# A change to a kernel

A Trainium2 kernel in Tile. Each change is traced through the code before it is run; then its result is given, and at the end why.

## The reference

~~~python
import numpy as np
import jax
import jax.numpy as jnp
def _softmax(x, axis=-1):
    return jax.nn.softmax(x, axis=axis)
def _gelu(x):
    return jax.nn.gelu(x, approximate=True)
def _silu(x):
    return jax.nn.silu(x)
def _sigmoid(x):
    return jax.nn.sigmoid(x)
def _layernorm(x, axis=-1, eps=1e-05):
    m = jnp.mean(x, axis=axis, keepdims=True)
    v = jnp.var(x, axis=axis, keepdims=True)
    return (x - m) / jnp.sqrt(v + eps)
def _scatter_add(tgt, idx, src, axis=0):
    return tgt.at[idx].add(src)
def _segment_sum(src, seg, n):
    return jax.ops.segment_sum(src, seg, n)
kernel_name = 'mk_gnn_ffn_d1_gnn_r8_ff7541'
def setup_inputs(seed: int=0):
    np.random.seed(seed)
    _w = jnp.asarray
    def _rec_inputs():
        import jax
        import jax.numpy as jnp
        _gk = jax.random.key(seed)
        x = -8.776e-05 + 1 * jax.random.normal(jax.random.fold_in(_gk, 1), (1250, 512), jnp.float32)
        _s = jax.random.randint(jax.random.fold_in(_gk, 2), (20000,), 0, 1250, jnp.int32)
        _d = jax.random.randint(jax.random.fold_in(_gk, 3), (20000,), 0, 1250, jnp.int32)
        _loop = jnp.arange(1250, dtype=jnp.int32)
        src = jnp.concatenate([_s, _d, _loop])
        dst = jnp.concatenate([_d, _s, _loop])
        _o = jnp.argsort(dst, stable=True)
        src = src[_o]
        dst = dst[_o]
        return (x, src, dst)
    x, src, dst = _rec_inputs()
    def _L0_gnn_setup():
        import jax, jax.numpy as jnp
        import numpy as np
        N, E, D = (1250, 20000, 512)
        def _graph_conv_max(x, src, dst, W_rel, b, W_root):
            agg = jax.ops.segment_max(x[src], dst, num_segments=N)
            agg = jnp.where(jnp.isfinite(agg), agg, 0.0)
            return agg @ W_rel.T + b + x @ W_root.T
        key = jax.random.key(seed)
        ks = jax.random.split(key, 8)
        x = jax.random.normal(ks[0], (N, D), dtype=jnp.float32)
        edge_index = jax.random.randint(ks[1], (2, E), 0, N, dtype=jnp.int64)
        s = 1.0 / np.sqrt(D)
        W1_rel = jax.random.uniform(ks[2], (D, D), jnp.float32, -s, s)
        b1 = jax.random.uniform(ks[3], (D,), jnp.float32, -s, s)
        W1_root = jax.random.uniform(ks[4], (D, D), jnp.float32, -s, s)
        W2_rel = jax.random.uniform(ks[5], (D, D), jnp.float32, -s, s)
        b2 = jax.random.uniform(ks[6], (D,), jnp.float32, -s, s)
        W2_root = jax.random.uniform(ks[7], (D, D), jnp.float32, -s, s)
        return {'x': x, 'edge_index': edge_index, 'W1_rel': W1_rel, 'b1': b1, 'W1_root': W1_root, 'W2_rel': W2_rel, 'b2': b2, 'W2_root': W2_root}
    _L0_gnn_all = _L0_gnn_setup()
    _L0_gnn_in = {k: v for k, v in _L0_gnn_all.items() if k in ('W1_rel', 'b1', 'W1_root', 'W2_rel', 'b2', 'W2_root')}
    del _L0_gnn_all
    def _L0_ffn_setup():
        import jax, jax.numpy as jnp
        import numpy as np
        B, T, D = (4, 1024, 512)
        E, F, CAP = (8, 256, 512)
        key = jax.random.key(seed)
        ks = jax.random.split(key, 6)
        s = 0.02
        return {'x': jax.random.normal(ks[0], (B, T, D), dtype=jnp.float32), 'Wr': jax.random.normal(ks[1], (D, E), dtype=jnp.float32) * s, 'W1': jax.random.normal(ks[2], (E, D, F), dtype=jnp.float32) * s, 'b1': jax.random.normal(ks[3], (E, F), dtype=jnp.float32) * s, 'W2': jax.random.normal(ks[4], (E, F, D), dtype=jnp.float32) * s, 'b2': jax.random.normal(ks[5], (E, D), dtype=jnp.float32) * s}
    _L0_ffn_all = _L0_ffn_setup()
    _L0_ffn_in = {k: v for k, v in _L0_ffn_all.items() if k in ('Wr', 'W1', 'b1', 'W2', 'b2')}
    del _L0_ffn_all
    return {'x': x, 'src': src, 'dst': dst, 'L0_gnn_W1_rel': _L0_gnn_in['W1_rel'], 'L0_gnn_b1': _L0_gnn_in['b1'], 'L0_gnn_W1_root': _L0_gnn_in['W1_root'], 'L0_gnn_W2_rel': _L0_gnn_in['W2_rel'], 'L0_gnn_b2': _L0_gnn_in['b2'], 'L0_gnn_W2_root': _L0_gnn_in['W2_root'], 'L0_ffn_Wr': _L0_ffn_in['Wr'], 'L0_ffn_W1': _L0_ffn_in['W1'], 'L0_ffn_b1': _L0_ffn_in['b1'], 'L0_ffn_W2': _L0_ffn_in['W2'], 'L0_ffn_b2': _L0_ffn_in['b2']}
def reference(x, src, dst, L0_gnn_W1_rel, L0_gnn_b1, L0_gnn_W1_root, L0_gnn_W2_rel, L0_gnn_b2, L0_gnn_W2_root, L0_ffn_Wr, L0_ffn_W1, L0_ffn_b1, L0_ffn_W2, L0_ffn_b2):
    import jax
    import jax.numpy as jnp
    def _L0_gnn_ref(x, edge_index, W1_rel, b1, W1_root, W2_rel, b2, W2_root):
        import jax, jax.numpy as jnp
        import numpy as np
        N, E, D = (1250, 20000, 512)
        def _graph_conv_max(x, src, dst, W_rel, b, W_root):
            agg = jax.ops.segment_max(x[src], dst, num_segments=N)
            agg = jnp.where(jnp.isfinite(agg), agg, 0.0)
            return agg @ W_rel.T + b + x @ W_root.T
        src, dst = (edge_index[0], edge_index[1])
        h = jax.nn.relu(_graph_conv_max(x, src, dst, W1_rel, b1, W1_root))
        h = jax.nn.relu(_graph_conv_max(h, src, dst, W2_rel, b2, W2_root))
        return h
    def _L0_ffn_ref(x, Wr, W1, b1, W2, b2):
        import jax, jax.numpy as jnp
        import numpy as np
        B, T, D = (4, 1024, 512)
        E, F, CAP = (8, 256, 512)
        Bb, Tt, Dd = x.shape
        N = Bb * Tt
        C = min(CAP, N)
        x_flat = x.reshape(N, Dd)
        logits = x_flat @ Wr
        probs = jax.nn.softmax(logits, axis=0)
        vals, idx = jax.lax.top_k(probs.T, C)
        selected = x_flat[idx]
        h = jax.nn.gelu(jnp.einsum('ecd,edf->ecf', selected, W1) + b1[:, None, :], approximate=False)
        out_e = jnp.einsum('ecf,efd->ecd', h, W2) + b2[:, None, :]
        weighted = vals[..., None] * out_e
        output = jnp.zeros_like(x_flat).at[idx.reshape(-1)].add(weighted.reshape(-1, Dd))
        return output.reshape(Bb, Tt, Dd)
    edge_index = jnp.stack([src, dst])
    x = x + _L0_gnn_ref(_layernorm(x, axis=-1), edge_index, L0_gnn_W1_rel, L0_gnn_b1, L0_gnn_W1_root, L0_gnn_W2_rel, L0_gnn_b2, L0_gnn_W2_root)
    x = x + _L0_ffn_ref(_layernorm(x, axis=-1)[None], L0_ffn_Wr, L0_ffn_W1, L0_ffn_b1, L0_ffn_W2, L0_ffn_b2)[0]
    return x
_drawn_inputs = setup_inputs
def setup_inputs(seed=0):
    import zlib
    import numpy as np
    out = dict(_drawn_inputs(seed))
    spreads = {}
    factors = {'L0_gnn_b1': 6.703,
     'L0_gnn_b2': 3.95,
     'L0_ffn_Wr': 8.0,
     'L0_ffn_W1': 8.0,
     'L0_ffn_b1': 64.0,
     'L0_ffn_W2': 8.0,
     'L0_ffn_b2': 64.0}
    for name, (base, spread) in spreads.items():
        noise = np.random.default_rng([zlib.crc32(name.encode()), seed]).standard_normal(out[name].shape)
        drawn = base * np.exp(spread * noise) if base else spread * noise
        out[name] = jnp.asarray(drawn.astype(out[name].dtype))
    for name, factor in factors.items():
        out[name] = (out[name] * factor).astype(out[name].dtype)
    return out
~~~

## The kernel

This version passes the check below. Parts that the changes do not touch are left out, as marked.

~~~python
from contextlib import ExitStack
import concourse.bass as bass
import concourse.tile as tile
from concourse import mybir
from concourse.bass import ds
from concourse.masks import make_identity
from concourse._compat import with_exitstack
F32 = mybir.dt.float32
I32 = mybir.dt.int32
BF16 = mybir.dt.bfloat16
AF = mybir.ActivationFunctionType
ALU = mybir.AluOpType
AX = mybir.AxisListType
PSUM = bass.MemoryType.PSUM
DRAM = bass.MemoryType.DRAM
P = 128
# ... lines 17 to 19 left out
    def __init__(self, tc, engine):
        self.tc, self.engine = tc, engine
# ... lines 22 to 28 left out
def fast_gnn(tc, ctx, sh, io, y_d):
# ... lines 30 to 32 left out
    TN, NT = sh["TN"], len(sh["rows"])
    N, D = x.shape
    KC = D // P
    LE = src.shape[1]
    NE = P * LE
    EPS = 1e-5
    BN, NB, BR = TN, NT, TN + 1
    C = NB * BR
    R = 2
    NR = NB * R
    K0 = 7
    LINES = 6
    TB = 3
    CAPS = (34, 15, 12, 11, 9, 8, 7, 5, 4, 2)
    W = 64
    NBIN = 40
    G = 4
    FRW = max(w for w in range(64, 200) if NE % w == 0)
    NF = NE // FRW
    dram = ctx.enter_context(tc.tile_pool(name="fdram", bufs=1, space=DRAM))
    keep = ctx.enter_context(tc.tile_pool(name="fkeep", bufs=1))
    dve, act, pe, pool, sp = (InOrder(tc, e) for e in (nc.vector, nc.scalar, nc.tensor, nc.gpsimd, nc.sync))
    key_d = dram.tile([1, NE + W], F32, name="key_d")
    table_d = [dram.tile([C + 2, D], F32, name=f"table{i}_d") for i in range(2)]
# ... lines 57 to 59 left out
    late_d = dram.tile([N, D], F32, name="ovf_d")
    acc = keep.tile([P, NT, D], F32, name="acc")
    ohs = keep.tile([P, NT, NR * TN], BF16, name="ohs")
    yT = ohs.rearrange("p t n -> p (t n)")[:, :2 * KC * N].bitcast(F32).rearrange("p (c n) -> p c n", c=KC)
    xh = keep.tile([P, NT, 3, D], BF16, name="xh")
    flag_i = keep.tile([1, 1], I32, name="flag_i")
    gctx = ctx.enter_context(ExitStack())
    gw = gctx.enter_context(tc.tile_pool(name="gw", bufs=1))
    gk = gctx.enter_context(tc.tile_pool(name="gwork", bufs=2))
    hp = gctx.enter_context(tc.tile_pool(name="hist", bufs=4))
    small = gctx.enter_context(tc.tile_pool(name="small", bufs=3))
    ps_t = gctx.enter_context(tc.tile_pool(name="ps_t", bufs=2, space=PSUM))
    ps_m = gctx.enter_context(tc.tile_pool(name="ps_m", bufs=2, space=PSUM))
    ps_q = gctx.enter_context(tc.tile_pool(name="ps_q", bufs=2, space=PSUM))
# ... lines 74 to 78 left out
    scratch = hp.tile([P, G * D], F32, name="hb")
# ... lines 80 to 86 left out
    for k, (t0, t1) in enumerate(((0, 3), (3, 6), (6, NT))):
# ... lines 88 to 92 left out
    taken = [0]
# ... lines 94 to 106 left out
    slot_i = gw.tile([P, NT], I32, name="slot_i")
    nat_i = gw.tile([P, NT, K0], I32, name="nat_i")
    for whole in (q_i, first_i, slot_i, nat_i):
# ... lines 110 to 123 left out
    after = borrowed(TN)
# ... lines 125 to 147 left out
    negrow = gk.tile([P, D], F32, name="line", bufs=LINES)[0:1, :]
    pool.memset(negrow, NEGT)
    zerorow = gk.tile([P, D], F32, name="line", bufs=LINES)[0:1, :]
    pool.memset(zerorow, 0.0)
    negh = gk.tile([P, D], F32, name="line", bufs=LINES)[0:1, :].bitcast(BF16)
# ... lines 153 to 155 left out
    for k in range(3):
        part = negh[:, :D] if k == 0 else negh[:, D:]
        sp.dma_start(xh[BN:BR, :, k, :], part.unsqueeze(1).to_broadcast([1, NT, D]))
    for tab in table_d:
        sp.dma_start(tab[:C, :].rearrange("(b r) d -> r b d", r=BR)[BN:BR],
                          negrow[:, :].unsqueeze(1).to_broadcast([1, NT, D]))
        sp.dma_start(tab[C:C + 1, :], negrow)
# ... lines 163 to 169 stand in the diff
        weights[layer][:2] = wroot, brow
    def load_rel(layer):
        wrel = gw.tile([P, KC, D], F32, name="wrel", bufs=1)
        sp.dma_start(wrel, io[f"w{layer + 1}_rel_t"].rearrange("(c p) n -> p c n", p=P))
        weights[layer][2] = wrel
    load_root(0)
    def stored(dest, rows):
        for p0, p1 in SPLIT:
            sp.dma_start(dest[p0:p1, :], rows[p0:p1])
    fr_f = gw.tile([1, NF], F32, name="fr_f")
    dve.tensor_copy(fr_f, fr_i)
    pfr = ps_m.tile([P, D], F32, name="pm")
# ... lines 182 to 194 left out
    found = hp.tile([P, G * D], F32, name="hb").bitcast(I32)[:, :NT * FRW].rearrange(
        "p (t j) -> p t j", j=FRW)
# ... lines 197 to 226 left out
    def parts(t, row, r1):
        act.copy(xh[:TN, t, 0, :], row)
        yield
        dve.tensor_sub(r1, row, xh[:TN, t, 0, :])
        act.copy(xh[:TN, t, 1, :], r1)
        yield
        dve.tensor_sub(xh[:TN, t, 2, :], r1, xh[:TN, t, 1, :])
        yield
    def parts_by_pe(t, row):
        act.copy(xh[:TN, t, 0, :], row)
        yield
        for k in (1, 2):
            pm = ps_m.tile([P, D], F32, name="pm")
# ... lines 240 to 244 left out
    def turned(rows, dest):
        pt = ps_t.tile([P, KC, P], F32, name="pt")
        for c in range(KC):
            pe.transpose(pt[:, c, :TN], rows[:, c * P:(c + 1) * P], ident[:TN, :TN])
        act.copy(dest, pt[:, :, :TN])
    rows_ahead = {}
    def fetch_row(layer, t):
        if t < NT:
            rows_ahead[t] = row = gk.tile([P, D], F32, name="ahead", bufs=4)
            sp.dma_start(row[:TN], table_d[layer][t * BR:t * BR + TN, :])
    ahead = {}
    def fetch_root(layer, t):
        if t < NT:
            ahead[t] = rl = gk.tile([P, D], F32, name="ahead", bufs=4)
            sp.dma_start(rl[:TN], root_d[layer][t * TN:(t + 1) * TN, :])
# ... lines 260 to 270 stand in the diff
        yield
        for c in range(KC):
            pe.matmul(pm[:TN], hT[:, c, :], wr[:, c, :], start=False, stop=(c == KC - 1))
            yield
        rt = gk.tile([P, D], F32, name="line", bufs=LINES)
        act.copy(rt[:TN], pm[:TN])
        sp.dma_start(root_d[layer][t * TN:(t + 1) * TN, :], rt[:TN])
# ... lines 278 to 299 left out
    first = gw.tile([P, NT], F32, name="first")
# ... lines 301 to 307 left out
    pnx = ps_m.tile([P, D], F32, name="pm")
# ... lines 309 to 315 left out
    over = gw.tile([P, NT], F32, name="over")
# ... lines 317 to 319 left out
    left = gw.tile([P, NT], F32, name="left")
# ... lines 321 to 326 left out
        cand = hp.tile([P, G * D], F32, name="hb")[:, :NB * TB * W].rearrange(
            "p (b t w) -> p b t w", t=TB, w=W)
# ... lines 329 to 351 left out
        for t, _ in lts:
# ... lines 353 to 372 left out
    def onehots(t):
        ob = ohs[:BR, t, :]
        dve.tensor_scalar(ob, ob, iota_p[:BR], None, op0=ALU.is_equal)
    def gathers(rows):
        hb = hp.tile([P, G * D], F32, name="hb").rearrange("p (g d) -> p g d", g=G)
        for k, (table, *idx) in enumerate(rows):
            table, idx = (table, idx[0]) if len(idx) == 1 else (table_d[table], late_i[idx[0]][:, idx[1]:idx[1] + 1])
            pool.indirect_dma_start(
                out=hb[:, k, :], out_offset=None, in_=table[:, :],
                in_offset=bass.IndirectOffsetOnAxis(ap=idx, axis=0))
        return hb, len(rows)
    def wide():
        return gk.tile([P, 2, D], F32, name="wide", bufs=2)
    def merged(hb_g, aw, fresh):
        hb, g = hb_g
        if g == 4 and fresh:
            dve.tensor_max(aw[:TN], hb[:TN, 0:2, :], hb[:TN, 2:4, :])
            return
        assert not fresh
        if g == 4:
            dve.tensor_max(hb[:TN, 0:2, :], hb[:TN, 0:2, :], hb[:TN, 2:4, :])
        if g == 3:
            dve.tensor_max(hb[:TN, 0, :], hb[:TN, 0, :], hb[:TN, 2, :])
        if g == 1:
            dve.tensor_max(aw[:TN, 0, :], aw[:TN, 0, :], hb[:TN, 0, :])
        else:
            dve.tensor_max(aw[:TN], aw[:TN], hb[:TN, 0:2, :])
    def folded(aw, into):
        dve.tensor_max(into, aw[:TN, 0, :], aw[:TN, 1, :])
    def grouped(rows):
        return [rows[j:j + G] for j in range(0, len(rows), G)]
    def own(layer, t):
# ... lines 405 to 411 stand in the diff
    def own_early(t):
        aw = wide()
        for k, hb_g in enumerate(early[t]):
            merged(hb_g, aw, k == 0)
        folded(aw, acc[:TN, t, :])
    def fetch_early(t):
        early.append([gathers(rows) for rows in grouped(own(0, t))])
    for t0 in range(0, NT, TB):
        listed(t0, min(t0 + TB, NT))
        for t in range(4 * (t0 // TB), min(4 * (t0 // TB) + 4, NT), 2):
# ... lines 422 to 437 left out
    ptot = ps_m.tile([P, D], F32, name="pm")
    pe.matmul(ptot[:TN, :NBIN], ones_b[:TN, :], cum[:TN, NT, :], start=True, stop=True)
    pos = ps_m.tile([P, D], F32, name="pm")
# ... lines 441 to 450 left out
    at = borrowed(NT, NBIN)
# ... lines 452 to 494 left out
    def block_steps(with_own):
        for t in range(NT):
            for b in range(NB):
                pq = ps_q.tile([P, R, D], F32, name="pq")
                for r in range(R):
                    oh = ohs[:BR, t, (b * R + r) * TN:(b * R + r + 1) * TN]
                    for k in range(3):
                        pe.matmul(pq[:TN, r, :], oh, xh[:BR, b, k, :], start=(k == 0), stop=(k == 2))
                yield
                if b == 0:
                    acc2 = gk.tile([P, R, D], F32, name="acc2", bufs=2)
                    act.copy(acc2[:TN], pq[:TN])
                else:
                    dve.tensor_max(acc2[:TN], acc2[:TN], pq[:TN])
                if b == NB - 1:
                    if t in with_own:
                        folded(acc2, acc2[:TN, 0, :])
                        dve.tensor_max(acc[:TN, t, :], acc[:TN, t, :], acc2[:TN, 0, :])
                    else:
# ... lines 514 to 542 stand in the diff
                    lists.add(k)
# ... lines 544 to 551 stand in the diff
                dve.tensor_max(aw[:TN, 0, :], hb_g[0][:TN, 0, :], hb_g[0][:TN, 1, :])
                assert len(rows) == 2
                whole(aw, False)
                continue
# ... lines 556 to 576 stand in the diff
            ao = aw[:, 0, :]
            if both:
                ao = gk.tile([P, D], F32, name="line", bufs=LINES)
                folded(aw, ao[:TN])
            stored(late_d[i * TN:(i + 1) * TN, :], ao)
        for i in range(NT):
            parts_ = [[(layer, i, k) for k in range(CAPS[i])][j:j + G] for j in range(0, CAPS[i], G)]
            for k, rows in enumerate(parts_):
                whole = (lambda aw, both, i=i: kept(aw, both, i)) if k + 1 == len(parts_) else None
                groups.append((rows, i, k == 0, whole))
        return groups
    def conv(layer, t, agT):
        pm = ps_m.tile([P, D], F32, name="pm")
        for c in range(KC):
# ... lines 591 to 609 stand in the diff
        inverted(t, t + 1)
        yn = gk.tile([P, D], F32, name="line", bufs=LINES)
        normed(t, yn[:TN])
        stored(y_d[t * TN:(t + 1) * TN, :], yn)
# ... lines 614 to 699 stand in the diff
def general_gnn(tc, ctx, sh, io, y_d):
    nc = tc.nc
    x, src, dst = io["x"], io["src"], io["dst"]
    ident, ones_row, ones_col = sh["ident"], sh["ones_row"], sh["ones_col"]
    TN, rows = sh["TN"], sh["rows"]
    NT = len(rows)
    N, D = x.shape
    KC = D // P
    NP = NT * P
    LE = src.shape[1]
    NE = P * LE
    EPS = 1e-5
    G = 4
    keep = ctx.enter_context(tc.tile_pool(name="keep", bufs=1))
    dram = ctx.enter_context(tc.tile_pool(name="dram", bufs=1, space=DRAM))
    xs = keep.tile([P, NT, D], F32, name="xs")
    yT = keep.tile([P, KC, N], F32, name="yT")
    gctx = ctx.enter_context(ExitStack())
    keep = gctx.enter_context(tc.tile_pool(name="wkeep", bufs=1))
# ... lines 719 to 743 left out
    with tc.tile_pool(name="srt", bufs=1) as sp, tc.tile_pool(name="srt2", bufs=2) as sp2, \
            tc.tile_pool(name="srt_ps", bufs=1, space=PSUM) as pp:
# ... lines 746 to 806 left out
            at = sp2.tile([P, NP], F32, name="at")
# ... lines 808 to 819 left out
    with tc.tile_pool(name="seg", bufs=1) as sp, tc.tile_pool(name="seg2", bufs=2) as sp2, \
            tc.tile_pool(name="seg_ps", bufs=2, space=PSUM) as pp:
# ... lines 822 to 839 left out
        first = sp.tile([P, P], F32, name="first")
# ... lines 841 to 867 left out
            row = sp2.tile([P, LE], F32, name="row")
# ... lines 869 to 878 left out
    ps_m = gctx.enter_context(tc.tile_pool(name="gps_m", bufs=3, space=PSUM))
# ... lines 880 to 896 left out
    with tc.tile_pool(name="ggw", bufs=1) as gw, tc.tile_pool(name="ggwork", bufs=2) as gk, \
            tc.tile_pool(name="ghist", bufs=7) as hp:
# ... lines 899 to 908 left out
        def root_part(layer, t):
            wroot, brow, _ = weights[layer]
            r = rows[t]
            pm = ps_m.tile([P, D], F32, name="pm")
            for c in range(KC):
                nc.tensor.matmul(pm[:r], yT[:, c, t * P:t * P + r], wroot[:, c, :],
                                 start=(c == 0), stop=False)
            nc.tensor.matmul(pm[:r], ones_row[:, :r], brow, start=False, stop=True)
            nc.scalar.copy(rootp[:r, t, :], pm[:r])
        def walk(layer, table):
            hd = hist_d[layer]
            prev = None
            for j0 in range(0, LE, G):
                g = min(G, LE - j0)
                hb = hp.tile([P, G, D], F32, name="hb")
# ... lines 924 to 956 left out
        def conv(layer, t):
            flat = hist_d[layer].rearrange("p j d -> (p j) d")
            r = rows[t]
            ag = gk.tile([P, D], F32, name="ag", bufs=3)
            nc.gpsimd.indirect_dma_start(
                out=ag[:, :], out_offset=None, in_=flat,
                in_offset=bass.IndirectOffsetOnAxis(ap=end_i[:, t:t + 1], axis=0))
            nc.vector.tensor_scalar_mul(ag, ag, has[:, t:t + 1])
            agT = gk.tile([P, KC, P], F32, name="agT")
            transposed(t, ag, agT[:, :, :r])
            pm = ps_m.tile([P, D], F32, name="pm")
            for c in range(KC):
                nc.tensor.matmul(pm[:r], agT[:, c, :r], weights[layer][2][:, c, :],
                                 start=(c == 0), stop=(c == KC - 1))
            hs = gk.tile([P, D], F32, name="hs", bufs=3)
            nc.vector.tensor_add(hs[:r], pm[:r], rootp[:r, t, :])
            return hs
# ... lines 974 to 992 left out
        for t in range(NT):
# ... lines 994 to 997 left out
            yn = gk.tile([P, D], F32, name="xn", bufs=3)
            normalized(t, yn)
            nc.sync.dma_start(y_d[t * P:t * P + r, :], yn[:r])
            transposed(t, yn, yT[:, :, t * P:t * P + r])
    gctx.close()
    return xs, yT
DENSE = 1
SHIFTS = (26, 22, 18, 14, 10, 6, 2, 0)
def pinned(tc):
# ... lines 1007 to 1013 stand in the diff
        self.KC, self.FC = KC, FC = D // P, F // P
        TN, rows = sh["TN"], sh["rows"]
        NT, N = len(rows), sum(rows)
        self.R = R = P // E
        CC = min(512, N) // P
        self.taken = 0
        def take(n, dtype=F32, of=spare):
            words = n if dtype in (F32, I32) else (n + 1) // 2
            part = of[:, self.taken:self.taken + words]
            self.taken += words
            return part if dtype == F32 else part.bitcast(dtype)[:, :n]
# ... lines 1025 to 1033 stand in the diff
        self.cand = take(8, I32)
        self.thr = take(CC)
        self.ccs = take(CC)
        self.lanes_b = take(P, BF16)
        self.low = take(P, BF16)
# ... lines 1039 to 1070 stand in the diff
        pool.affine_select(out=alike_v, in_=alike_v, compare_op=ALU.is_ge, fill=0.0, base=0,
                           pattern=[[-R, E], [0, R]], channel_multiplier=1)
        pool.affine_select(out=alike_v, in_=alike_v, compare_op=ALU.is_ge, fill=0.0, base=R - 1,
                           pattern=[[R, E], [0, R]], channel_multiplier=-1)
        pool.memset(self.mask, 1.0)
        pool.affine_select(out=self.mask, in_=self.mask, compare_op=ALU.is_equal, fill=0.0, base=0,
                           pattern=[[-R, E]], channel_multiplier=1)
        pool.memset(self.ones, 1.0)
        pool.memset(self.low, 1.0)
        pool.affine_select(out=self.low, in_=self.low, compare_op=ALU.is_ge, fill=0.0, base=0,
                           pattern=[[1, P]], channel_multiplier=-1)
        CC = self.thr.shape[1]
# ... lines 1083 to 1089 left out
        pool.iota(self.pay.rearrange("p (t e) k -> p t e k", e=E)[:, :, :, 1], pattern=[[1, NT], [0, E]],
                  base=0, channel_multiplier=0, allow_small_or_imprecise_dtypes=True)
        dve.tensor_single_scalar(self.cand[:, 7:8], self.lane_i, 3, op=ALU.bitwise_and)
        dve.tensor_single_scalar(self.lane_i, self.lane_i, R - 1, op=ALU.bitwise_and)
        for i, shift in enumerate(SHIFTS[:-1]):
            dve.tensor_single_scalar(self.cand[:, i:i + 1], self.lane_i, shift, op=ALU.logical_shift_left)
    def logits(self, t, pl):
        dve, act, pe, pool, sp = self.engines
        r, TN, KC = self.sh["rows"][t], self.sh["TN"], self.KC
        E = self.sh["fw1"].shape[0]
        if not self.rep_made:
            self.rep_made = True
            for c in range(KC):
                act.copy(self.wr_rep[:, c], self.wr_s[:, c].unsqueeze(2).to_broadcast([P, E, self.R]))
# ... lines 1104 to 1109 stand in the diff
        k = e * self.FC + f
        self.engines[1].activation(self.hT[:, f, c0:c0 + w], ph[:, :w], AF.Gelu, bias=self.fb1_s[:, k:k + 1])
    def dense_steps(self):
        dve, act, pe, pool, sp = self.engines
        TN, rows, KC, FC = self.sh["TN"], self.sh["rows"], self.KC, self.FC
        NT = len(rows)
        cuts = [0, 4, 7, NT]
        for e in range(DENSE):
# ... lines 1118 to 1128 stand in the diff
                        if k == 1:
                            yield
                    if early:
                        self.waiting.append((e, f, c0, w, ph))
                    else:
                        self.hidden(e, f, c0, w, ph)
                    yield
            for t in range(NT):
                r = rows[t]
                po = self.bank()
                self.bias(po[:r], e, r)
                for f in range(FC):
                    pe.matmul(po[:r], self.hT[:, f, t * TN:t * TN + r], w2[:, f, :],
                              start=False, stop=(f == FC - 1))
                act.copy(self.res[e][:r, t, :], po[:r])
                yield
    def softmax(self):
        dve, act, pe, pool, sp = self.engines
        sm = self.sm
        dve.reduce_max(sm[:, 0:1], self.tops, axis=AX.X)
        dve.tensor_scalar_mul(sm[:, 1:2], sm[:, 0:1], -1.0)
        dve.memset(sm[:, 2:3], 0.0)
# ... lines 1151 to 1162 stand in the diff
            next(self.steps, None)
def expert_choice(tc, ctx, sh, xs, yT, y_d, out, head):
    nc = tc.nc
    dve, act, pe, pool, sp = pinned(tc)
    ident, rows, TN = sh["ident"], sh["rows"], sh["TN"]
    fw1, fw2 = sh["fw1"], sh["fw2"]
    E, D, F = fw1.shape
    N = out.shape[0]
    KC = D // P
    FC = F // P
    NT = len(rows)
    CAP = min(512, N)
    CC = CAP // P
    R = P // E
    NE = NT * E
    alike, cand, prob, pay = head.alike, head.cand, head.prob, head.pay
    beside = head.beside
    rp = ctx.enter_context(tc.tile_pool(name="route", bufs=1))
    rp2 = ctx.enter_context(tc.tile_pool(name="route2", bufs=2))
    fwp = ctx.enter_context(tc.tile_pool(name="fwp", bufs=3))
    ps_t = ctx.enter_context(tc.tile_pool(name="fps_t", bufs=2, space=PSUM))
    ps_m = ctx.enter_context(tc.tile_pool(name="fps_m", bufs=4, space=PSUM))
# ... lines 1185 to 1199 left out
    head.bias = bias
    head.bank = lambda: ps_m.tile([P, D], F32, name="pm")
    weights = {}
    def fetch(e):
        if e < E:
            w1 = fwp.tile([P, KC, F], F32, name="w1")
            sp.dma_start(w1, fw1[e].rearrange("(c p) f -> p c f", p=P))
            w2 = fwp.tile([P, FC, D], F32, name="w2")
            sp.dma_start(w2, fw2[e].rearrange("(c p) d -> p c d", p=P))
            weights[e] = (w1, w2)
# ... lines 1210 to 1217 left out
    base = rp.tile([P, 1], I32, name="base")
# ... lines 1219 to 1223 left out
    left = rp.tile([P, NT, E], F32, name="left_e")
    jk = rp.tile([P, N], F32, name="jk")
    bound = cand[:, 0:1]
    late = []
    for i, shift in enumerate(SHIFTS):
        cnt = rp2.tile([P, 1], F32, name="cnt")
        dve.tensor_scalar(jk, prob, bound.bitcast(F32), None, op0=ALU.is_ge,
                          op1=ALU.add, accum_out=cnt)
        sat = rp2.tile([P, 1], F32, name="sat")
# ... lines 1233 to 1245 stand in the diff
        if shift:
            ahead = rp2.tile([P, 1], I32, name="ahead_b")
            dve.tensor_tensor(ahead, base, cand[:, i + 1:i + 2], op=ALU.bitwise_or)
        unit = float(1 << shift)
        step_i = rp2.tile([P, 1], I32, name="step_i")
        dve.tensor_scalar(step_i, pn, unit if shift else 4.0 / R, -unit, op0=ALU.mult, op1=ALU.add)
        if shift:
            bound = rp2.tile([P, 1], I32, name="bound")
            dve.tensor_tensor(bound, ahead, step_i, op=ALU.bitwise_or)
            dve.tensor_tensor(base, base, step_i, op=ALU.bitwise_or)
        def add(step_i=step_i, h=halves[:, (0 if shift >= 14 else 1):(1 if shift >= 14 else 2)]):
            dve.scalar_tensor_tensor(h, step_i, 1.0, h, op0=ALU.mult, op1=ALU.add)
# ... lines 1258 to 1279 left out
        pr = ps_m.tile([P, D], F32, name="pm")
# ... lines 1281 to 1291 left out
    pt_ = ps_m.tile([P, D], F32, name="pm")
# ... lines 1293 to 1305 left out
    at = rp.tile([P, NT, E], F32, name="at")
# ... lines 1307 to 1309 left out
    over = rp.tile([P, NE, CC - 1], F32, name="over")
# ... lines 1311 to 1313 left out
    dve.reduce_sum(acol, over, axis=AX.X)
# ... lines 1315 to 1321 left out
    def listed(e):
# ... lines 1323 to 1332 left out
        got = rp2.tile([P, CC, 5], F32, name="got")
# ... lines 1334 to 1357 left out
    def expert(e, idx, val, ysel):
        w1, w2 = weights.pop(e)
# ... lines 1360 to 1366 left out
        hT = rp2.tile([P, FC, CAP], F32, name="hT")
        for f in range(FC):
            ph = ps_m.tile([P, D], F32, name="pm")
# ... lines 1370 to 1376 left out
            po = ps_m.tile([P, D], F32, name="pm")
# ... lines 1378 to 1393 left out
    made = listed(DENSE)
# ... lines 1395 to 1398 left out
    for e in range(DENSE, E):
# ... lines 1400 to 1406 left out
        if e + 1 < E:
            made = listed(e + 1)
# ... lines 1409 to 1429 left out
):
    nc = tc.nc
    N, D = x.shape
# ... lines 1433 to 1435 left out
    dram = ctx.enter_context(tc.tile_pool(name="ydram", bufs=1, space=DRAM))
# ... lines 1437 to 1443 left out
    sh = {"ident": ident, "ones_row": ones_row, "ones_col": ones_col,
          "wr": wr, "fw1": fw1, "fb1_t": fb1_t, "fw2": fw2, "fb2": fb2}
    TN = 125
    assert N % TN == 0
    fast = dict(TN=TN, rows=[TN] * (N // TN))
    wide = dict(TN=P, rows=[min(P, N - t * P) for t in range((N + P - 1) // P)])
    flags = const.tile([1, 1], I32, name="flags")
    with ExitStack() as st:
        xs, yT, flag_i, head = fast_gnn(tc, st, {**sh, **fast}, io, y_d[0])
        nc.vector.tensor_copy(flags, flag_i)
        expert_choice(tc, st, {**sh, **fast}, xs, yT, y_d[0], out, head)
    n_again = nc.values_load(flags[0:1, 0:1], min_val=0, max_val=1)
    with tc.For_i(0, n_again, 1):
        with ExitStack() as st:
# ... lines 1458 to 1470 stand in the diff
    import numpy as np
    import concourse.bacc as bacc
    from concourse.bass_utils import run_bass_kernel_spmd as run
    a = {k: np.asarray(v) for k, v in inputs.items()}
    n, d = a["x"].shape
    n_edges = a["src"].shape[0]
# ... lines 1477 to 1483 left out
    given = {
# ... lines 1485 to 1501 left out
    for name, v in given.items():
        v = np.ascontiguousarray(v)
        arrays[f"in_{name}"] = v
        args.append(nc.dram_tensor(f"in_{name}", v.shape, mybir.dt.from_np(v.dtype), kind="ExternalInput").ap())
    args.append(nc.dram_tensor("out_0", (n, d), F32, kind="ExternalOutput").ap())
# ... lines 1507 to 1510 left out
~~~

## The check

Each version is built for the chip and then run in the instruction-level simulator with its race detector on. The run must end, and the outputs must be finite and agree with the reference within bounds. A version can fail by a data race, a semaphore race, a deadlock, NaN or inf, wrong values, a read of memory that it has not written, or a refusal by the build. The simulator fills memory that was never written with NaN and refuses most reads of bytes that still belong to an earlier tile. Tile gives a tile its slot at its first write; tiles of one tag take their slots in the order in which the code first writes them, while other ready work may be reordered; a deadlock over slots is found when the kernel is built. The race detector takes semaphore waits and drains, with what follows from them, as order. Queue order serves between TensorE's matmuls and transposes, except in the row-tile case below; on another engine it does not order a compute instruction's write after an earlier compute instruction's read, whatever the distance. It also counts as data races, when nothing orders them, two engines on one PSUM bank and 32-partition quadrant, reads included; two matmuls from different row tiles of one tiling mode into one bank and quadrant; and two Pool instructions in which different Q7 cores both read or both write the same 16 partitions, the cores being counted from each operand's start partition. A wait on an engine's compute instruction covers its earlier compute instructions. Most reads of SBUF or PSUM bytes last written under another tensor's name are refused, padding included.

## Change 1, to the kernel above

~~~diff
--- before.py
+++ after.py
@@ -163,7 +163,7 @@
         sp.dma_start(tab[C + 1:C + 2, :], zerorow)
     weights = [[None] * 3, [None] * 3]
     def load_root(layer):
-        wroot = gw.tile([P, KC, D], F32, name="wroot", bufs=1)
+        wroot = keep.tile([P, KC, D], F32, name="wroot")
         sp.dma_start(wroot, io[f"w{layer + 1}_root_t"].rearrange("(c p) n -> p c n", p=P))
         brow = gw.tile([1, D], F32, name="brow", bufs=1)
         sp.dma_start(brow, io[f"b{layer + 1}"])
@@ -260,11 +260,11 @@
     def root_part(layer, t):
         wr, br, _ = weights[layer]
         hT = gk.tile([P, KC, TN], F32, name="turn", bufs=3)
-        turned(rows_ahead.pop(t)[:TN], hT)
-        if t + 3 < NT:
+        turned(rows_ahead.pop(t)[:TN] if layer == 0 else acc[:TN, t, :], hT)
+        if layer == 0 and t + 3 < NT:
             fetch_row(layer, t + 3)
-        else:
-            fetch_root(layer, t + 3 - NT)
+        elif t + 3 >= NT:
+            fetch_root(layer, order[layer][t + 3 - NT])
         yield
         pm = ps_m.tile([P, D], F32, name="pm")
         pe.matmul(pm[:TN], ones_row[:, :TN], br, start=True, stop=False)
@@ -405,7 +405,6 @@
         return [(table_d[layer], nat_i[:, t, k:k + 1]) for k in range(K0)]
     def back(t):
         return [(late_d, slot_i[:, t:t + 1])]
-    EARLY = 4
     KEPT = 3
     early = []
     begin_rows(half, NT)
@@ -514,29 +513,37 @@
                         folded(acc2, acc[:TN, t, :])
                 yield
     ROOT_PIECES = 2 + KC
+    LEAD = 6
     BEFORE = 4
     def in_turn(pieces):
         for piece in pieces:
             yield from piece
-    def first_phase(layer, lead, groups, lists, blocks, done):
-        roots = in_turn([root_part(layer, t) for t in range(NT)])
-        n_steps, given = NT * NB, 0
-        def step():
-            nonlocal done, given
-            if layer == 0 and done % NB == 4 and done // NB + 2 < NT:
-                onehots(done // NB + 2)
-            if layer == 0 and done == NB + 2:
+    class Blocks:
+        def __init__(self, layer, with_own, during):
+            self.layer, self.during = layer, during
+            self.steps = block_steps(with_own)
+            self.roots = in_turn([root_part(layer, t) for t in range(NT)])
+            self.done = self.given = self.base = 0
+        def step(self, roots=True):
+            if self.layer == 0 and self.done % NB == 4 and self.done // NB + 2 < NT:
+                onehots(self.done // NB + 2)
+            if self.layer == 0 and self.done == NB + 2:
                 own_early(2)
-            next(blocks)
-            done += 1
-            while given < done * ROOT_PIECES * NT // n_steps:
-                next(roots, None)
-                given += 1
-            next(blocks)
-        while done < lead:
-            step()
+            next(self.steps)
+            self.done += 1
+            while roots and self.given < (self.done - self.base) * ROOT_PIECES * NT // (self.during - self.base):
+                next(self.roots, None)
+                self.given += 1
+            next(self.steps)
+        def over(self):
+            return self.done == NT * NB
+    def first_part(layer, blocks, lists):
+        groups = late_groups(layer)
+        lead = blocks.done + BEFORE
+        if layer:
+            blocks.base = blocks.done
         for n, (rows, i, fresh, whole) in enumerate(groups):
-            due = lead + BEFORE + (n_steps - lead - BEFORE) * n // len(groups)
+            due = lead + (blocks.during - lead) * n // len(groups)
             for k in range(NT):
                 if len(lists) < min(n + 3, NT) and k not in lists:
                     late_list(k)
@@ -544,8 +551,8 @@
             if 2 * n > len(groups) and weights[layer][2] is None:
                 load_rel(layer)
             hb_g = gathers(rows)
-            while done < due:
-                step()
+            while blocks.done < due:
+                blocks.step()
             if fresh:
                 aw = wide()
             if len(rows) < 4 and fresh:
@@ -556,21 +563,13 @@
             merged(hb_g, aw, fresh)
             if whole:
                 whole(aw, True)
-        while done < n_steps:
-            step()
-        for _ in roots:
+        while blocks.done < blocks.during:
+            blocks.step()
+        for _ in blocks.roots:
             pass
     def joined(aw, t):
         folded(aw, aw[:TN, 0, :])
         dve.tensor_max(acc[:TN, t, :], acc[:TN, t, :], aw[:TN, 0, :])
-    def own_groups(layer, tiles):
-        groups = []
-        for t in tiles:
-            parts_ = grouped(own(layer, t))
-            for k, rows in enumerate(parts_):
-                whole = (lambda aw, both, t=t: joined(aw, t)) if k + 1 == len(parts_) else None
-                groups.append((rows, None, k == 0, whole))
-        return groups
     def late_groups(layer):
         groups = []
         def kept(aw, both, i):
@@ -591,19 +590,16 @@
             pe.matmul(pm[:TN], agT[:, c, :], weights[layer][2][:, c, :], start=(c == 0), stop=False)
         pe.matmul(pm[:TN], ident[:TN, :TN], ahead.pop(t)[:TN], start=False, stop=True)
         return pm
+    ready = set()
     def hidden(t, pm):
-        row = gk.tile([P, D], F32, name="line", bufs=LINES)
-        act.activation(row[:TN], pm[:TN], AF.Relu)
-        stored(table_d[1][t * BR:t * BR + BN, :], row)
-        fetch_root(0, t + 3)
-        r1 = gk.tile([P, D], F32, name="line", bufs=LINES)
-        yield from parts(t, row[:TN], r1[:TN])
+        act.activation(acc[:TN, t, :], pm[:TN], AF.Relu)
+        stored(table_d[1][t * BR:t * BR + BN, :], acc[:, t, :])
+        ready.add(t)
+        yield
     def residual(t, pm):
-        xt = x_tiles[t % 6]
-        fetch_root(1, t + 3)
-        fetch_x(t + 3)
-        yield
+        xt = x_tiles[order[1].index(t) % 3]
         dve.scalar_tensor_tensor(acc[:TN, t, :], pm[:TN], 0.0, xt[:TN], op0=ALU.max, op1=ALU.add)
+        fetch_x(order[1].index(t) + 3)
         moments(t)
         spread(t, t + 1)
         yield
@@ -614,86 +610,113 @@
         yield
         turned(yn[:TN], yT[:, :, t * TN:(t + 1) * TN])
         yield
+        while second.done < 7 * NB:
+            yield
         head.logits(t, ps_t.tile([P, KC, P], F32, name="pt").rearrange("p c n -> p (c n)"))
         yield
-    def second_phase(layer, finish, beside):
-        going, turns = [], {}
-        def on():
+    def last_part(layer, blocks, starts, finish, at, beside):
+        fetched, going = {}, []
+        def fetch(k):
+            if k >= NT:
+                return
+            t = order[layer][k]
+            if layer == 0 and t < KEPT:
+                if t == 0:
+                    hb_g = gathers([(late_d, slot_i[:, j:j + 1]) for j in range(KEPT)])
+                    for j in range(KEPT):
+                        fetched[j] = hb_g
+            else:
+                fetched[t] = [gathers(rows) for rows in grouped(own(layer, t) + back(t))]
+        def tile_work(k):
+            t = order[layer][k]
+            got = fetched.pop(t)
+            if layer == 0 and t < KEPT:
+                dve.tensor_max(acc[:TN, t, :], acc[:TN, t, :], got[0][:TN, t, :])
+            else:
+                aw = wide()
+                merged(got[0], aw, True)
+                yield
+                merged(got[1], aw, False)
+                while blocks.done < (t + 1) * NB:
+                    yield
+                joined(aw, t)
+            yield
+            if not blocks.over():
+                yield
+            hT = gk.tile([P, KC, TN], F32, name="turn", bufs=3)
+            turned(acc[:TN, t, :], hT)
+            yield
+            pm = conv(layer, t, hT)
+            if k + 3 < NT:
+                fetch_root(layer, order[layer][k + 3])
+            yield
+            yield from finish(t, pm)
+        fetch(0)
+        begun = tick = 0
+        while begun < NT or going:
+            if not blocks.over():
+                blocks.step(roots=False)
+            else:
+                beside()
+            if tick in at:
+                at[tick]()
+            if begun < NT and tick >= starts[begun]:
+                fetch(begun + 1)
+                going.append(tile_work(begun))
+                begun += 1
             for g in list(going):
                 if next(g, True):
                     going.remove(g)
-        def own_rest(t):
-            aw = wide()
-            for k, rows in enumerate(grouped(own(layer, t))):
-                merged(gathers(rows), aw, k == 0)
-            joined(aw, t)
-        def backs(tiles):
-            hb, _ = gathers([(late_d, slot_i[:, t:t + 1]) for t in tiles])
-            for k, t in enumerate(tiles):
-                dve.tensor_max(acc[:TN, t, :], acc[:TN, t, :], hb[:TN, k, :])
-        def turn(t):
-            turns[t] = gk.tile([P, KC, TN], F32, name="turn", bufs=3)
-            turned(acc[:TN, t, :], turns[t])
-        def ended(*tiles):
-            for t in tiles:
-                if t not in turns:
-                    turn(t)
-                if t + 1 in ready:
-                    turn(t + 1)
-                g = finish(t, conv(layer, t, turns.pop(t)))
-                next(g)
-                on()
-                going.append(g)
-        own_rest(4)
-        backs((0, 1, 2, 3))
-        ready = (0, 1, 2, 3)
-        own_rest(5)
-        ended(0, 1)
-        own_rest(6)
-        ended(2, 3)
-        backs((4, 5, 6, 7))
-        ready = (4, 5, 6, 7)
-        own_rest(7)
-        ended(4, 5)
-        own_rest(8)
-        ended(6, 7)
-        own_rest(9)
-        beside()
-        backs((8, 9))
-        ready = (8, 9)
-        if layer == 1:
-            head.constants()
-            head.begin(4)
-        ended(8, 9)
-        while going:
-            on()
-            if layer == 1:
-                head.begin(1)
-    first_phase(0, 6, late_groups(0) + own_groups(0, range(KEPT, EARLY)), set(),
-                block_steps(set(range(KEPT))), 0)
+            tick += 1
+    order = {0: (3, 0, 1, 2, 4, 5, 6, 7, 8, 9), 1: tuple(range(NT))}
+    first = Blocks(0, set(range(KEPT)), 50)
+    for _ in range(LEAD):
+        first.step()
+    first_part(0, first, set())
     pbad = ps_m.tile([P, D], F32, name="pm")
     pe.matmul(pbad[:1, :1], bads, ones_col, start=True, stop=True)
     dve.tensor_scalar(flag_i, pbad[:1, :1], 1.0, None, op0=ALU.min)
-    ready_steps = 5
-    blocks = block_steps(set())
+    second = None
+    splits, whole = {}, set()
+    def next_layer():
+        nonlocal second
+        if second is None:
+            second = Blocks(1, set(), 55)
+        for t, g in splits.items():
+            if next(g, True):
+                whole.add(t)
+        t = len(splits)
+        if t < NT and t in ready:
+            r1 = gk.tile([P, D], F32, name="line", bufs=LINES)
+            splits[t] = parts(t, acc[:TN, t, :], r1[:TN])
+            next(splits[t])
+        if second.done < NB and second.done in whole:
+            second.step(roots=False)
+    last_part(0, first, (0, 4, 7, 10, 14, 20, 26, 32, 38, 43), hidden, {5: lambda: load_root(1)}, next_layer)
+    while len(whole) < NT:
+        next_layer()
+    first_part(1, second, set(range(NT)))
+    words = ohs.rearrange("p t n -> p (t n)").bitcast(F32)[:, KC * N:]
+    x_tiles = [words[:, k * D:(k + 1) * D] for k in range(3)]
+    def fetch_x(k):
+        if k < NT:
+            t = order[1][k]
+            sp.dma_start(x_tiles[k % 3][:TN], x[t * TN:(t + 1) * TN, :])
+    spare_w = keep.tile([P, KC, D], F32, name="wroot").rearrange("p c d -> p (c d)")
+    head = Routing(tc, sh, words[:, 3 * D:], xh.rearrange("p t k d -> p (t k d)").bitcast(F32), spare_w, yT)
+    def wide_q():
+        pq = ps_q.tile([P, R, D], F32, name="pq")
+        return pq[:, 0, :], pq[:, 1, :]
+    head.wide = [wide_q, wide_q, lambda: [ps_m.tile([P, D], F32, name="pm") for f in range(2)]]
     def begun():
-        load_root(1)
-        for _ in range(2 * ready_steps):
-            next(blocks)
-    second_phase(0, hidden, begun)
-    for t in range(3):
-        fetch_row(1, t)
-    first_phase(1, 10, late_groups(1) + own_groups(1, range(EARLY)), set(range(NT)), blocks, ready_steps)
-    head = Routing(tc, sh, ohs.rearrange("p t n -> p (t n)").bitcast(F32)[:, KC * N:],
-                   xh.rearrange("p t k d -> p (t k d)").bitcast(F32), yT)
-    head.wide = lambda: ps_q.tile([P, R, D], F32, name="pq")
-    x_tiles = [head.left[:, k * D:(k + 1) * D] for k in range(6)]
-    def fetch_x(t):
-        if t < NT:
-            sp.dma_start(x_tiles[t % 6][:TN], x[t * TN:(t + 1) * TN, :])
-    for t in range(3):
-        fetch_x(t)
-    second_phase(1, residual, lambda: None)
+        head.load()
+        for k in range(3):
+            fetch_x(k)
+    def dense():
+        if not head.made:
+            head.constants()
+        head.begin(1)
+    last_part(1, second, (0, 4, 9, 13, 17, 22, 26, 30, 35, 39), residual, {0: head.load_dense, 5: begun}, dense)
     head.softmax()
     gctx.close()
     return acc, yT, flag_i, head
@@ -1007,7 +1030,7 @@
     nc = tc.nc
     return [InOrder(tc, e) for e in (nc.vector, nc.scalar, nc.tensor, nc.gpsimd, nc.sync)]
 class Routing:
-    def __init__(self, tc, sh, spare, spare2, yT):
+    def __init__(self, tc, sh, spare, spare2, spare_w, yT):
         self.tc, self.sh, self.yT = tc, sh, yT
         self.engines = dve, act, pe, pool, sp = pinned(tc)
         E, D, F = sh["fw1"].shape
@@ -1025,9 +1048,9 @@
         self.take = take
         self.wr_s = take(KC * E).rearrange("p (c e) -> p c e", c=KC)
         self.wr_rep = take(KC * P).rearrange("p (c e r) -> p c e r", c=KC, r=R)
-        self.prob = take(N)
         self.tops = take(NT)
         self.sm = take(4)
+        self.prob = take(N)
         self.alike = take(P)
         self.mask = take(E)
         self.lane_i = take(1, I32)
@@ -1039,32 +1062,37 @@
         self.ones = take(P, BF16)
         self.pay = take(NT * E * 5, BF16).rearrange("p (n k) -> p n k", k=5)
         self.fb1_s = take(E * FC)
-        self.dense = [(take(KC * F).rearrange("p (c f) -> p c f", c=KC),
-                       take(FC * D).rearrange("p (c d) -> p c d", c=FC)) for e in range(DENSE)]
-        self.left = spare[:, self.taken:]
+        self.taken = 0
+        self.dense = [(take(KC * F, of=spare_w).rearrange("p (c f) -> p c f", c=KC),
+                       take(FC * D, of=spare_w).rearrange("p (c d) -> p c d", c=FC)) for e in range(DENSE)]
         self.taken = 0
         self.hT = take(FC * N, of=spare2).rearrange("p (c n) -> p c n", c=FC)
         self.res = [take(NT * D, of=spare2).rearrange("p (t d) -> p t d", d=D) for e in range(DENSE)]
         self.rep_made = False
         self.waiting = []
+        self.have = set()
         self.steps = self.dense_steps()
-        sp.dma_start(self.wr_s, sh["wr"].rearrange("(c p) e -> p c e", p=P))
+        self.made = False
+    def load(self):
+        self.engines[4].dma_start(self.wr_s, self.sh["wr"].rearrange("(c p) e -> p c e", p=P))
+    def load_dense(self):
+        sp = self.engines[4]
+        for e, (w1, w2) in enumerate(self.dense):
+            sp.dma_start(w1, self.sh["fw1"][e].rearrange("(c p) f -> p c f", p=P))
+            sp.dma_start(w2, self.sh["fw2"][e].rearrange("(c p) d -> p c d", p=P))
     @staticmethod
     def words(sh):
         E, D, F = sh["fw1"].shape
         NT, N = len(sh["rows"]), sum(sh["rows"])
         KC, FC, CC = D // P, F // P, min(512, N) // P
-        return (KC * E + KC * P + N + NT + 4 + P + E + 9 + 2 * CC + 3 * P // 2 + NT * E * 5 // 2 + E * FC
-                + DENSE * (KC * F + FC * D)), FC * N + DENSE * NT * D
+        return (KC * E + KC * P + N + NT + 4 + P + E + 9 + 2 * CC + 3 * P // 2 + NT * E * 5 // 2 + E * FC,
+                FC * N + DENSE * NT * D, DENSE * (KC * F + FC * D))
     def constants(self):
         dve, act, pe, pool, sp = self.engines
-        fw1, fw2 = self.sh["fw1"], self.sh["fw2"]
-        E, R = fw1.shape[0], self.R
+        E, R = self.sh["fw1"].shape[0], self.R
         NT = len(self.sh["rows"])
         sp.dma_start(self.fb1_s, self.sh["fb1_t"])
-        for e, (w1, w2) in enumerate(self.dense):
-            sp.dma_start(w1, fw1[e].rearrange("(c p) f -> p c f", p=P))
-            sp.dma_start(w2, fw2[e].rearrange("(c p) d -> p c d", p=P))
+        self.made = True
         pool.iota(self.lane_i, pattern=[[0, 1]], base=0, channel_multiplier=1)
         pool.memset(self.alike, 1.0)
         alike_v = self.alike.rearrange("p (e r) -> p e r", r=R)
@@ -1104,6 +1132,7 @@
         for c in range(KC):
             pe.matmul(pl[:, :r], self.wr_rep[:, c].rearrange("p e r -> p (e r)"),
                       self.yT[:, c, t * TN:t * TN + r], start=(c == 0), stop=(c == KC - 1))
+        self.have.add(t)
         act.copy(self.prob[:, t * TN:t * TN + r], pl[:, :r])
         dve.reduce_max(self.tops[:, t:t + 1], self.prob[:, t * TN:t * TN + r], axis=AX.X)
     def hidden(self, e, f, c0, w, ph):
@@ -1118,11 +1147,13 @@
             w1, w2 = self.dense[e]
             for n, (t0, t1) in enumerate(zip(cuts, cuts[1:])):
                 c0, w = t0 * TN, sum(rows[t0:t1])
-                early = e == 0 and n < 2
+                early = e == 0
+                while early and any(t not in self.have for t in range(t0, t1)):
+                    yield
                 if early:
-                    both = self.wide()
+                    both = self.wide[n]()
                 for f in range(FC):
-                    ph = both[:, f, :] if early else self.bank()
+                    ph = both[f] if early else self.bank()
                     for k in range(KC):
                         pe.matmul(ph[:, :w], w1[:, k, f * P:(f + 1) * P], self.yT[:, k, c0:c0 + w],
                                   start=(k == 0), stop=(k == KC - 1))
@@ -1151,12 +1182,13 @@
         act.activation(self.prob, self.prob, AF.Exp, bias=sm[:, 1:2], accum_out=sm[:, 2:3])
         dve.reciprocal(sm[:, 3:4], sm[:, 2:3])
         dve.tensor_scalar_mul(self.prob, self.prob, sm[:, 3:4])
-        self.begin(8)
+        while len(self.waiting) < self.FC * 3:
+            next(self.steps)
         for job in self.waiting:
             self.hidden(*job)
     def begin(self, n):
         for _ in range(n):
-            if len(self.waiting) < 2 * self.FC:
+            if len(self.waiting) < self.FC * 3:
                 next(self.steps)
     def beside(self, n=1):
         for _ in range(n):
@@ -1233,13 +1265,13 @@
         dve.tensor_single_scalar(sat, cnt, CAP - 0.5, op=ALU.is_gt)
         pn = ps_x.tile([P, 1], F32, name="pn")
         pe.matmul(pn, alike, sat, start=True, stop=True)
-        if i == 0:
-            for t in range(NT):
+        if i in (1, 2):
+            for t in range(NT // 2) if i == 1 else range(NT // 2, NT):
                 r = rows[t]
                 pt = ps_t.tile([P, KC, P], F32, name="pt")
                 pe.transpose(pt[:r, 0, :], prob[:, t * TN:t * TN + r], ident)
                 act.copy(pcol[:r, t, :], pt[:r, 0, :].rearrange("p (e r) -> p e r", r=R)[:, :, 0])
-        else:
+        elif i:
             beside()
         for job in late:
             job()
@@ -1458,13 +1490,15 @@
             xs, yT = general_gnn(tc, st, {**sh, **wide}, io, y_d[1])
             both = {**sh, **wide}
             spool = st.enter_context(tc.tile_pool(name="spare", bufs=1))
-            first, second = (spool.tile([P, n], F32, name=f"spare{k}") for k, n in enumerate(Routing.words(both)))
-            head = Routing(tc, both, first, second, yT)
+            parts = [spool.tile([P, n], F32, name=f"spare{k}") for k, n in enumerate(Routing.words(both))]
+            head = Routing(tc, both, *parts, yT)
+            head.load()
+            head.load_dense()
             head.constants()
             with tc.tile_pool(name="lps", bufs=2, space=PSUM) as lps:
                 for t in range(len(both["rows"])):
                     head.logits(t, lps.tile([P, D], F32, name="pl"))
-                head.wide = lambda: lps.tile([P, 2, D], F32, name="pw")
+                head.wide = [lambda: [lps.tile([P, D], F32, name=f"pw{f}", bufs=3) for f in range(2)]] * 3
                 head.softmax()
             expert_choice(tc, st, both, xs, yT, y_d[1], out, head)
 def kernel(**inputs):
~~~

### Trace

1. The diff, hunk by hunk.
 - `load_root`: `wroot` moves from `gw` to `keep` (tag `wroot`, 8 KiB).
 - `root_part`: layer 1 transposes `acc[:TN, t, :]` instead of a row fetched from `table_d[1]`; roots are prefetched by `order`.
 - `EARLY` is removed and `LEAD = 6` added.
 - `first_phase` becomes class `Blocks` plus `first_part`, with counters `done`, `given`, `base` and `during`.
 - `own_groups` is removed.
 - `hidden` writes relu into `acc[t]`; `residual` uses three x tiles.
 - `second_phase` becomes `last_part`, with ticks, `starts`, `fetched` and `at`.
 - `next_layer` makes the bf16 splits into `xh` and steps `second`.
 - `Routing`: `spare_w`, `load`, `load_dense`, `have`, and `wide` as a list; `prob` moves within the spare.
 - Bisection transposes are spread over i = 1 and 2.
 - General path: three spare tiles, PSUM tags `pw0` and `pw1` with 3 bufs.

2. `wroot` in `keep`. The first tile is read by layer 0 roots, which `for _ in blocks.roots` exhausts in `first_part(0)`. The second is written at tick 5 of `last_part(0)`, the third (`spare_w`) after `first_part(1)`. Each earlier tile has its last reader in the code before the next first write, so slots do not wait in a circle. `spare_w` needs KC*F + FC*D = 1024 + 1024 = 2048 words and has 4*512 = 2048. `load_dense` writes it under its own name at tick 0 of `last_part(1)`. It closes.

3. `Blocks(0, ..., 50)`. Six LEAD steps, then `first_part`, whose last loop runs to done = 50. In `last_part(0)` each tick steps once, so after the step of tick n, done = 51 + n; done = 100 at tick 49, and `beside` = `next_layer` runs from tick 50. Tile 9 (k = 9, start 43) merges at 43 and 44, then waits for done >= 100; `joined` at tick 49, `turned` at 50, `conv` at 51, `hidden` with `ready.add(9)` at 52, end at 53. Tile 8 waits for 90 (tick 39) and is ready at 43. Tile 3 needs 40 and done is already 51. Every `joined` therefore follows its block fold. The order holds here.

4. Does `hidden` overwrite `acc[t]` while layer 0 still needs it? Layer 0 roots take `rows_ahead`, and `turned` and `joined` of the same tile come before it in code. It closes. What matters next is who overwrites `acc[t]` in layer 1 before `root_part(1, t)` reads it.

5. `next_layer`, by calls. `parts` has three yields, so the fourth `next(g, True)` returns True and `whole.add(t)` runs. One new split starts per call, as `t = len(splits)`.
 - Call 1 (tick 50): split 0 gets its first `next`; `second.done` = 0 is not in `whole`.
 - Call 4 (tick 53): split 0 ends, `whole` = {0}; `second.done < NB and second.done in whole` is true, so a step follows and done = 1.
 - Call 8, a middle one: split 4 ends, done goes from 4 to 5.
 - Call 10: split 9 starts (tile 9 has been ready since tick 52).
 - Call 13: split 9 ends, `whole` = {0..9}. Before the test done = 9; 9 < NB = 10 and 9 is in `whole`, so `second.step(roots=False)` runs and done = 10.
 The loop `while len(whole) < NT` leaves only after that call. Splits finish at most one per call, and the step comes in the same call, so done is always 10 on leaving.

6. What does that tenth step execute? `step` calls `next(self.steps)` twice. The first runs the matmuls of t = 0, b = 9. With `roots=False`, the while over `self.roots` does nothing. The second runs `dve.tensor_max(acc2[:TN], acc2[:TN], pq[:TN])`, then, since b == NB - 1 and `with_own` is `set()`, `folded(acc2, acc[:TN, t, :])` with t = 0. `acc[0]` now holds the layer 1 neighbour maximum from the one-hot blocks, not the hidden row.

7. Has `root_part(1, 0)` read `acc[0]` before? `self.roots` is a lazy generator, and every step of `second` so far had `roots=False`. Then `first_part(1, ...)` sets `blocks.base = blocks.done` = 10. Its first step makes done = 11, and `given < (11 - 10) * 60 // (55 - 10)` = 1 lets one `next` run: `turned(acc[:TN, 0, :], hT)`. That is after the fold in program order. Tile tracks this as a read after a write and keeps that order, so there is no race and the bytes are finite, but they are the wrong quantity. Base 9 would have run the roots between the two `next` calls of step 10, before the fold; the count in step 5 gives 10.

8. Other tiles: `acc[t]` is folded at done = 10(t + 1). For t = 1 at done = 20, given is 10*60//45 = 13, and `turned` of root 1 is the seventh piece, so it is in time. For t = 4 at done = 50, given = 53 against 25. Roots 5 to 9 finish by done = 55. Only tile 0 is hit: 125 rows.

9. Effect. For rows 0..124, the root term becomes agg @ W_root instead of h @ W_root. A maximum over many relu neighbours differs greatly from the node's own row. It enters `pm`, `residual`, layernorm, the router and the output. The split in `xh` and `table_d[1]` hold true rows, so the aggregate itself stays right.

10. `ohs` reuse in `last_part(1)`. `words` starts at word 5000, tile 4 of 1250 words each. The x tiles cover 5000..6535 (tiles 4 and 5) and are written at tick 5 after done = 61. `wr_s` through `sm` end near 7094, still tile 5. `prob` covers 7094..8343, tiles 5 and 6; `logits` waits for `second.done >= 70`. `yT` covers tiles 0 to 3, done since 40. The first `residual` is also at tick 5, after `at[tick]()` has issued `fetch_x`. `constants` runs only when the blocks are over. The spare has 7500 - 1536 = 5964 words against 2369 needed. It closes.

11. PSUM. Fast path: `ps_t` 2, `ps_m` 2 and `ps_q` 2*2 banks make 8. The third `wide` takes both `pm` slots, only once tiles 7, 8 and 9 are in `have`, when tile 9's `conv` is behind. `softmax` drains six waiting jobs. The general path's `pl` 2 + `pw0` 3 + `pw1` 3 is 8 banks with six held. No circle is seen.

12. `hb` slots: tile k holds two and `fetch(k+1)` writes two more, four in all with `bufs=4`, and tile k's merges depend on none later. The kept tiles share one. It closes. The name `first` is rebound to a `Blocks`; whether a closure in left-out lines still reads the old tile cannot be told.

13. Weighing. The only fault that printed lines settle is the fold of block 0 into `acc[0]` before layer 1's root product reads it, certain on every schedule since it is program order. It raises no race and no NaN. The forecast is finite values beyond the bounds for the first 125 rows at least.

Verdict before the run: it gives wrong values (chance of passing: 5 in 100).

### Result

The version gave wrong values.

~~~text
output 0 (1250, 512): relative error 1.034e-01 (under 2e-2 is asked for); farthest at (94, 107): -10.273164749145508 for -5.568239688873291
~~~

## Trying a fix

Steps 5 to 7 found it. Row 94 of the message's (94, 107) lies in tile 0, rows 0 to 124. The tenth `second.step(roots=False)` folds block results into `acc[0]` before `root_part(1, 0)` transposes it. Stopping `next_layer` at nine steps leaves the tenth to `first_part`, which advances the roots before the fold.

~~~diff
--- before.py
+++ after.py
@@ -691,5 +691,5 @@
             splits[t] = parts(t, acc[:TN, t, :], r1[:TN])
             next(splits[t])
-        if second.done < NB and second.done in whole:
+        if second.done < NB - 1 and second.done in whole:
             second.step(roots=False)
     last_part(0, first, (0, 4, 7, 10, 14, 20, 26, 32, 38, 43), hidden, {5: lambda: load_root(1)}, next_layer)
~~~

`next_layer` now leaves `done` at 9, so `base` is 9. The next step makes `done` 10 and `given` may reach 1 * 60 // 46 = 1: root 0 is transposed before the fold. For tile 1, 11 * 60 // 46 = 14 exceeds the seven pieces needed. Block 9 reads `xh[9]`, whose split is complete. The small risk is a slot wait from one later step, or a second wrong value behind the first. Chance of passing: 88 in 100.

The patched version passed the check.

The run confirms that holding `next_layer` at nine steps brings the values within bounds in the simulator; the patched version was not run on a chip. The patch cures the fault, since root 0 now reads `acc[0]` before the fold. It gives up one block step ahead of `first_part(1, ...)`, whose `lead` falls from 14 to 13. The rest of the change stays, and no other printed place shows the same slip.

## Why change 1 failed

The deciding order is that of the code, and Tile keeps it between a read of a tile and a later write as it does between a write and a later read. It therefore preserves a misplaced overwrite faithfully. Before change 1, layer 1 roots read `table_d[1]` through `rows_ahead`, so folding into `acc` was harmless. A chip would compute the same wrong values, since the order is in the program (not run).

The trace in hindsight. The forecast was right, by the real cause. Steps 5 to 7 decided it, and recounting calls, ticks and root pieces confirms them. Step 9 is false in one phrase, "becomes agg @ W_root": at that read `acc[0]` holds only the one-hot block maximum, since own and late rows join in `last_part`. Step 8's claim that only tile 0 loses its hidden row before the root read follows from its counts. The patched version agrees with it; there the tenth step moves, and with it `base` and `lead` fall by one. Its pass also bears out, for the simulator, what steps 2, 4 and 10 to 12 closed. Step 12's remark on the name `first` rested on left-out lines. No second fault was named, and none showed.

To carry over. When a change makes a lazy generator read a buffer that another generator overwrites in place, count how many steps the pre-loop takes with the reader switched off, and check for each part of the buffer that its read stands in the code order before its overwrite.
